# A change to a kernel

A Trainium2 kernel in Tile for eight cores. Each change is traced through the code before it is run; then its result is given, and at the end why.

## The inputs

From the reference program:

~~~python
kernel_name = 'mk_prb_d1_jaxref_r4_629cec'
~~~

The reference program's inputs, by name, type and shape, before any split over the cores:

~~~text
L0_attn_x: bfloat16 [2, 2048, 256]
L0_attn_W_dq: bfloat16 [256, 64]
L0_attn_W_uq: bfloat16 [64, 256]
L0_attn_W_dkv: bfloat16 [256, 64]
L0_attn_W_uk: bfloat16 [64, 256]
L0_attn_W_uv: bfloat16 [64, 256]
L0_attn_W_o: bfloat16 [256, 256]
L0_ffn_ln1_w: bfloat16 [256]
L0_ffn_ln1_b: bfloat16 [256]
L0_ffn_q_w: bfloat16 [256, 256]
L0_ffn_q_b: bfloat16 [256]
L0_ffn_k_w: bfloat16 [256, 256]
L0_ffn_k_b: bfloat16 [256]
L0_ffn_v_w: bfloat16 [256, 256]
L0_ffn_v_b: bfloat16 [256]
L0_ffn_o_w: bfloat16 [256, 256]
L0_ffn_o_b: bfloat16 [256]
L0_ffn_ln2_w: bfloat16 [256]
L0_ffn_ln2_b: bfloat16 [256]
L0_ffn_router_w: bfloat16 [256, 16]
L0_ffn_fc1_w: bfloat16 [16, 256, 1024]
L0_ffn_fc1_b: bfloat16 [16, 1024]
L0_ffn_fc2_w: bfloat16 [16, 1024, 256]
L0_ffn_fc2_b: bfloat16 [16, 256]
~~~

## The kernel

This version passes the check below. Parts that the changes do not touch are left out, as marked.

~~~python
import numpy as np
import ml_dtypes
import concourse.bass as bass
from concourse import mybir
from concourse.kernels.custom_comms.mesh import tile_mesh_allgather_device, tile_mesh_alltoall_device
BF = mybir.dt.bfloat16
F32 = mybir.dt.float32
I32 = mybir.dt.int32
U32 = mybir.dt.uint32
AF = mybir.ActivationFunctionType
ALU = mybir.AluOpType
AX = mybir.AxisListType
# ... lines 13 to 28 left out
def _tables():
    bf = ml_dtypes.bfloat16
    t = {}
    t["ident"] = np.eye(128).astype(bf)
    t["identf"] = np.eye(128).astype(np.float32)
    c = np.eye(256) - 1.0 / 256
    t["cmat"] = np.ascontiguousarray(c.reshape(2, 128, 256).transpose(1, 0, 2)).astype(bf)
    p = np.arange(128)
    idn2 = np.zeros((128, 2, 128), np.float32)
    msk2 = np.zeros((128, 2, 128), np.float32)
    for h in range(2):
        q = (p % 64) + 64 * h
        idn2[p, h, q] = 1
        msk2[:, h, :] = np.where(p[None, :] > q[:, None], NEG, 0.0)
    t["idn2"] = idn2.astype(bf)
    t["msk2"] = msk2.astype(bf)
    mskt = np.zeros((128, 2, 128), np.float32)
    for h in range(2):
        mskt[:, h, :] = np.where(p[None, :] < ((p % 64) + 64 * h)[:, None], NEG, 0.0)
    t["mskt"] = mskt.astype(bf)
# ... lines 49 to 51 left out
    m5 = np.stack([eq(b), eq(b) & lt(q), eq(b) & eq(q), eq(b) & eq(q) & lt(j), lt(b), np.ones((128, 128), bool)], 1)
    t["rmat"] = m5.astype(np.float32).astype(bf)
    percore = np.zeros((8, 128, 12), np.float32)
    for c in range(8):
        percore[c, :, 0:8] = np.arange(8)[None, :] < c
        percore[c, :, 8:12] = c * 512 + np.arange(4)[None, :] * 128 + p[:, None]
    t["percore"] = percore
    t["iota"] = np.tile(np.stack([np.arange(16), np.arange(16) * 512.0], 0)[None], (128, 1, 1)).astype(np.float32)
    return t
def kernel(tc, ins, outs):
    nc = tc.nc
    out = outs[0]
    g = {k[3:]: v for k, v in ins.items()}
    pid = nc.partition_id()
    tb = {k: nc.inline_tensor(v, name="tbl_" + k) for k, v in _tables().items()}
    from contextlib import ExitStack
    es = ExitStack()
    with es:
        cst = es.enter_context(tc.sbuf_pool(name="cst", bufs=1))
        wk = es.enter_context(tc.sbuf_pool(name="wk", bufs=2))
        pp = es.enter_context(tc.sbuf_pool(name="pp", bufs=4))
        ps = es.enter_context(tc.psum_pool(name="ps", bufs=2))
        dr = es.enter_context(tc.tile_pool(name="dr", bufs=1, space=bass.MemoryType.DRAM))
        def st_tile(shape=None, dtype=F32):
            return ps.tile(shape or [128, 512], dtype, tag="st", name="st", bufs=3)
        def mx_tile():
            return ps.tile([128, 2, 512], F32, tag="mx", name="mx", bufs=2)
        def pv_tile():
            return ps.tile([128, 512], F32, tag="pv", name="pv", bufs=1)
        def const(name, shape, dtype, src, eng=None):
            t = cst.tile(shape, dtype, name=name)
            (eng or nc.sync).dma_start(out=t[:], in_=src)
# ... lines 84 to 94 left out
        for n, k in enumerate(("q", "k", "v")):
            nc.scalar.dma_start(out=wqkv[:, :, n, :], in_=g[f"ffn_{k}_w"].rearrange("(h p) c -> p h c", p=128))
        ln1 = cst.tile([128, 2, 2], BF, name="ln1")
        with nc.allow_non_contiguous_dma(reason="small vectors"):
# ... lines 99 to 108 left out
        bcast = lambda v, n: v.rearrange("(o n) -> o n", o=1).broadcast_to([128, n])
        bB = cst.tile([128, 192], BF, name="bB")
        for n, k in enumerate(("q", "k", "v")):
            nc.scalar.dma_start(out=bB[:, 64 * n : 64 * n + 64], in_=bcast(g[f"ffn_{k}_b"], 64))
        idn2 = const("idn2", [128, 2, 128], BF, tb["idn2"][:, :, :])
        msk2 = const("msk2", [128, 2, 128], BF, tb["msk2"][:, :, :])
        mskt = const("mskt", [128, 2, 128], BF, tb["mskt"][:, :, :])
# ... lines 116 to 119 left out
        for n in range(2):
            z = cst.tile([128, 4, 2, 2, 4, 64], BF, name=f"zb{n}")
            nc.gpsimd.memset(z[:], 0.0)
            nc.gpsimd.memset(z[:, :, :, 1, :, 32:33].rearrange("p t a h o -> p (t a) (h o)"), 1.0)
            Zb.append(z)
        whl = cst.tile([128, 2, 2, 384], BF, name="whl")
        lnf = cst.tile([128, 2, 2], F32, name="lnf")
        nc.vector.tensor_scalar(out=lnf[:, 0, :], in0=ln1[:, 0, :], scalar1=0.25, scalar2=None, op0=ALU.mult)
        nc.vector.tensor_copy(out=lnf[:, 1, :], in_=ln1[:, 0, :])
        wTp = st_tile([128, 2, 512], BF)
        for h in range(2):
            nc.tensor.transpose(wTp[:, 0, h * 128 : h * 128 + 128], wdd[:, h, :], ident[:])
        wT = cst.tile([128, 2, 128], BF, name="wT")
        nc.scalar.copy(out=wT[:], in_=wTp[:, 0, 0:256].rearrange("p (h c) -> p h c", h=2))
        mq = st_tile()
        for h in range(2):
            nc.tensor.matmul(mq[:, h * 64 : h * 64 + 64], wT[0:64, h, :], wu[0:64, 0, :], start=True, stop=True)
        mk = st_tile()
        for h in range(2):
            nc.tensor.matmul(mk[:, h * 128 : h * 128 + 128], wT[64:128, h, :], wu[64:128, :, :].rearrange("p a c -> p (a c)"), start=True, stop=True)
        for h in range(2):
            for lo, hi, src, k in ((0, 64, wqkv[:, h, 0, :], 0), (64, 192, wqkv[:, h, 1:3, :].rearrange("p n c -> p (n c)"), 1)):
                nc.vector.tensor_scalar(out=whl[:, 0, h, lo:hi], in0=src, scalar1=lnf[:, k, h : h + 1], scalar2=None, op0=ALU.mult)
                nc.vector.scalar_tensor_tensor(out=whl[:, 1, h, lo:hi], in0=src, scalar=lnf[:, k, h : h + 1], in1=whl[:, 0, h, lo:hi], op0=ALU.mult, op1=ALU.subtract)
        for src, lo, w, sc in ((mq, 192, 64, 0.25), (mk, 256, 128, 1.0)):
            sv = src[:, 0 : 2 * w].rearrange("p (h c) -> p h c", h=2)
            nc.scalar.activation(out=whl[:, 0, :, lo : lo + w], in_=sv, func=AF.Copy, scale=sc)
            nc.vector.scalar_tensor_tensor(out=whl[:, 1, :, lo : lo + w], in0=sv, scalar=sc, in1=whl[:, 0, :, lo : lo + w], op0=ALU.mult, op1=ALU.subtract)
        wc = cst.tile([128, 2, 2, 384], BF, name="wc")
        for ho in range(2):
            m = st_tile()
            n = 0
            for hl in range(2):
                for hi in range(2):
                    nc.tensor.matmul(m[:, 0:384], cmat[:, hi, ho * 128 : ho * 128 + 128], whl[:, hl, hi, :], start=n == 0, stop=n == 3)
                    n += 1
            nc.scalar.copy(out=wc[:, 0, ho, :], in_=m[:, 0:384])
            nc.vector.tensor_tensor(out=wc[:, 1, ho, :], in0=m[:, 0:384], in1=wc[:, 0, ho, :], op=ALU.subtract)
        lnb = cst.tile([128, 2, 128], BF, name="lnb")
        for h in range(2):
            nc.gpsimd.tensor_copy(out=lnb[:, h, :], in_=ln1[:, 1, h : h + 1].to_broadcast([128, 128]))
        bias = cst.tile([128, 192], F32, name="bias")
        m = st_tile()
        for h in range(2):
            nc.tensor.matmul(m[:, 0:192], lnb[:, h, :], wqkv[:, h, :, :].rearrange("p n c -> p (n c)"), start=h == 0, stop=h == 1)
        nc.vector.tensor_tensor(out=bias[:], in0=m[:, 0:192], in1=bB[:], op=ALU.add)
        nc.vector.tensor_scalar(out=bias[:, 0:64], in0=bias[:, 0:64], scalar1=0.25, scalar2=None, op0=ALU.mult)
        QT = {}
        KT = {}
        VV = []
        for c in range(4):
            for a in range(2):
                QT[a, c] = cst.tile([128, 2, 512], BF, name=f"qt{a}{c}")
                KT[a, c] = cst.tile([128, 2, 512], BF, name=f"kt{a}{c}")
            v = cst.tile([128, 2, 4, 4, 32], BF, name=f"vv{c}")
# ... lines 175 to 192 stand in the diff
            rr = wk.tile([128, 2, 4], F32, name="rr", tag="rr", bufs=2)
# ... lines 194 to 254 stand in the diff
                for pair in range(2):
                    r = hh * 8 + pair * 4
                    nc.sync.dma_start(
# ... lines 258 to 299 stand in the diff
                    nc.tensor.transpose(
                        tp[:, half, 64 * b : 64 * b + 64],
# ... lines 302 to 310 stand in the diff
        obB = const("obB", [128, 256], BF, bcast(g["ffn_o_b"], 256), nc.gpsimd)
        w2B = const("w2B", [128, 256], BF, bcast(g["ffn_ln2_w"], 256), nc.gpsimd)
        b2B = const("b2B", [128, 256], BF, bcast(g["ffn_ln2_b"], 256), nc.gpsimd)
        rmat = const("rmat", [128, 6, 128], BF, tb["rmat"][:, :, :])
        iot = const("iot", [128, 2, 16], F32, tb["iota"][:, :, :])
        pc = const("pc", [128, 12], F32, tb["percore"][bass.ds(pid, 1), :, :].rearrange("o p c -> (o p) c"))
        x_own = cst.tile([128, 4, 256], BF, name="x_own")
        xv = g["attn_x"].rearrange("b (i q s j) d -> b i q s j d", i=4, q=4, s=8)
        for i in range(4):
            for b in range(2):
                for q in range(4):
                    nc.sync.dma_start(
                        out=x_own[64 * b + 16 * q : 64 * b + 16 * q + 16, i, :],
                        in_=xv[b, i, q, bass.ds(pid, 1), :, :].rearrange("o j d -> (o j) d"),
                    )
        base = [cst.tile([128, 256], F32, name=f"base{i}") for i in range(4)]
        mvo = cst.tile([128, 4, 2], F32, name="mvo")
        def rsqrt(out_, var):
            n = var.shape[1]
# ... lines 330 to 425 stand in the diff
            mm(1, Tb[:].rearrange("p i e -> p (i e)"))
            for r in range(8):
                mm(2, mr[:, r, :])
# ... lines 429 to 479 stand in the diff
            nc.sync.dma_start(out=fc1[:, e], in_=g["ffn_fc1_w"][e].rearrange("(h p) f -> p h f", p=128))
            nc.sync.dma_start(out=fc2[:, e], in_=g["ffn_fc2_w"][e].rearrange("(f p) d -> p f d", p=128))
        f1r = const("f1r", [16, 128], BF, g["ffn_fc1_b"].rearrange("e (f p) -> (e f) p", p=128))
        b2E = cst.tile([128, 2, 256], BF, name="b2E")
        for e in range(2):
            nc.gpsimd.dma_start(out=b2E[:, e, :], in_=g["ffn_fc2_b"][e : e + 1, :].broadcast_to([128, 256]))
        b2S = cst.tile([128, 2, 256], F32, name="b2S")
        nc.gpsimd.tensor_scalar(out=b2S[:], in0=b2E[:], scalar1=0.8, scalar2=None, op0=ALU.mult)
        tp = st_tile([128, 1024], BF)
        nc.tensor.transpose(tp[:, 0:16], f1r[:], ident[0:16, 0:16])
        f1b = cst.tile([128, 16], F32, name="f1b")
        nc.vector.tensor_copy(out=f1b[:], in_=tp[:, 0:16])
        eall = dr.tile([8, 2, 128, 4, 256], BF, name="eall")
        def experts(idu):
# ... lines 494 to 499 stand in the diff
                )
# ... lines 501 to 542 stand in the diff
            for b in range(2):
                for q in range(4):
# ... lines 545 to 567 stand in the diff
~~~

## The check

Each version is built for the chip and then run in the instruction-level simulator with its race detector on. The run must end, and the outputs must be finite and agree with the reference within bounds. A version can fail by a data race, a semaphore race, a deadlock, NaN or inf, wrong values, a read of memory that it has not written, or a refusal by the build. The simulator fills memory that was never written with NaN and refuses most reads of bytes that still belong to an earlier tile. Tile gives a tile its slot at its first write; tiles of one tag take their slots in the order in which the code first writes them, while other ready work may be reordered; a deadlock over slots is found when the kernel is built. The race detector takes semaphore waits and drains, with what follows from them, as order. Queue order serves between TensorE's matmuls and transposes, except in the row-tile case below; on another engine it does not order a compute instruction's write after an earlier compute instruction's read, whatever the distance. It also counts as data races, when nothing orders them, two engines on one PSUM bank and 32-partition quadrant, reads included; two matmuls from different row tiles of one tiling mode into one bank and quadrant; and two Pool instructions in which different Q7 cores both read or both write the same 16 partitions, the cores being counted from each operand's start partition. A wait on an engine's compute instruction covers its earlier compute instructions. Most reads of SBUF or PSUM bytes last written under another tensor's name are refused, padding included.

## Change 1, to the kernel above

~~~diff
--- before.py
+++ after.py
@@ -175,18 +175,102 @@
             nc.gpsimd.memset(v[:], 0.0)
             nc.gpsimd.memset(v[:, :, :, :, 16:17].rearrange("p a k h o -> p (a k) (h o)"), 1.0)
             VV.append(v)
+        clk = {"PE": 14.0, "ACT": 14.0, "DVE": 14.0, "POOL": 14.0}
+        free = {"st": [0.0] * 3, "mx": [0.0] * 2, "pt": [0.0] * 3, "pv": [0.0]}
+        events = {}
+        tasks = []
+        now = [14.0]
+        HOP = 0.2
+        class Task:
+            def __init__(self, gen, ready, prio):
+                self.gen, self.ready, self.prio = gen, ready, prio
+                self.step = None
+                self.done = False
+                self.pull()
+            def pull(self):
+                nxt = next(self.gen, None)
+                if nxt is None:
+                    self.done = True
+                    return
+                self.step = nxt
+        def fork(gen, prio=1, delay=0.0):
+            tasks.append((gen, now[0] + HOP + delay, prio))
+        def run(gens):
+            live = [Task(gen, 14.0, prio) for gen, prio in gens]
+            def adopt():
+                while tasks:
+                    gen, ready, prio = tasks.pop(0)
+                    t = Task(gen, ready, prio)
+                    if not t.done:
+                        live.append(t)
+            adopt()
+            while True:
+                live = [t for t in live if not t.done]
+                if not live:
+                    break
+                best = None
+                for n, t in enumerate(live):
+                    eng, cost = t.step[0], t.step[1]
+                    if eng == "EVT":
+                        if cost not in events:
+                            continue
+                        start = max(t.ready, events[cost])
+                        key = (start, -1, start, n)
+                    else:
+                        start = max(clk[eng], t.ready + (t.step[3] if len(t.step) > 3 else 0.0))
+                        ok = True
+                        for r, k in (t.step[2] if len(t.step) > 2 else {}).items():
+                            if k > 0:
+                                if len(free[r]) < k:
+                                    ok = False
+                                    break
+                                start = max(start, sorted(free[r])[k - 1])
+                        if not ok:
+                            continue
+                        key = (start, t.prio, t.ready, n)
+                    if best is None or key < best[0]:
+                        best = (key, t, start)
+                assert best is not None, [t.step for t in live]
+                _, t, start = best
+                eng, cost = t.step[0], t.step[1]
+                if eng == "EVT":
+                    t.ready = start
+                    now[0] = start - HOP
+                    t.pull()
+                else:
+                    end = start + cost
+                    clk[eng] = end
+                    for r, k in (t.step[2] if len(t.step) > 2 else {}).items():
+                        if k > 0:
+                            free[r] = sorted(free[r])[k:]
+                        else:
+                            free[r] += [end + HOP] * -k
+                    t.ready = end + HOP
+                    now[0] = end
+                    t.pull()
+                adopt()
+        def signal(name, delay=0.0):
+            events[name] = now[0] + HOP + delay
+        def act(n):
+            return 0.051 + 0.000833 * n
+        def dve(n):
+            return 0.064 + 0.001042 * n
         def project(c):
             xT = wk.tile([128, 2, 512], BF, name="xT", tag="xT", bufs=2)
+            yield "PE", 0.5, {"st": 1}
             t = st_tile([128, 2, 512], BF)
             for half in range(2):
                 for k in range(4):
                     nc.tensor.transpose(t[:, half, k * 128 : k * 128 + 128], x_tok[:, 4 * c + k, half * 128 : half * 128 + 128], ident[:])
+            yield "ACT", act(1024), {"st": -1}
             nc.scalar.copy(out=xT[:], in_=t[:])
             mv = wk.tile([128, 4, 2], F32, name="mv", tag="mv", bufs=2)
             for k in range(4):
+                yield "DVE", 0.41
                 bs = wk.tile([128, 6], F32, name="bs", tag="bs", bufs=4)
                 nc.vector.bn_stats(out=bs[:], in_=x_tok[:, 4 * c + k, :])
                 nc.vector.bn_aggr(out=mv[:, k, :], in_=bs[:])
+            yield "POOL", 2.2
             ve = wk.tile([128, 2, 4], F32, name="ve", tag="ve", bufs=2)
             nc.gpsimd.tensor_scalar(out=ve[:, 0, :], in0=mv[:, :, 1], scalar1=1.0 + EPS, scalar2=EPS * EPS, op0=ALU.mult, op1=ALU.add)
             nc.gpsimd.tensor_scalar(out=ve[:, 1, :], in0=mv[:, :, 1], scalar1=EPS, scalar2=None, op0=ALU.add)
@@ -194,61 +278,96 @@
             nc.gpsimd.tensor_tensor(out=rr[:], in0=ve[:], in1=halfc[:].rearrange("p (a b) -> p a b", a=2), op=ALU.pow)
             tq = wk.tile([128, 4, 2, 3, 64], F32, name="tq", tag="tq", bufs=2)
             z = Zb[c % 2]
+            def assemble(a, sl, first):
+                for qk in range(2):
+                    src = tq[:, sl, a, qk, :].rearrange("p t (h c) -> p t h c", h=4)
+                    zz = z[:, sl, a, qk]
+                    lo, hi2 = ((16, 48), (48, 16))[qk]
+                    n = sl.stop - sl.start
+                    yield "POOL", 0.1 + 0.17 * n
+                    nc.gpsimd.tensor_copy(out=zz[:, :, :, 0:16], in_=src)
+                    nc.gpsimd.tensor_copy(out=zz[:, :, :, hi2 : hi2 + 16], in_=zz[:, :, :, 0:16])
+                    if first:
+                        yield "DVE", 0.15
+                        nc.vector.tensor_tensor(out=zz[:, :, :, lo : lo + 16], in0=src, in1=zz[:, :, :, 0:16], op=ALU.subtract)
+                    else:
+                        yield "POOL", 0.1 + 0.15 * n
+                        nc.gpsimd.tensor_tensor(out=zz[:, :, :, lo : lo + 16], in0=src, in1=zz[:, :, :, 0:16], op=ALU.subtract)
             for k in range(4):
+                yield "PE", 0.7, {"st": 1}
                 m = st_tile()
                 n = 0
                 for hl in range(2):
                     for h in range(2):
                         nc.tensor.matmul(m[:, 0:384], xT[:, h, k * 128 : k * 128 + 128], wc[:, hl, h, :], start=n == 0, stop=n == 3)
                         n += 1
+                yield "DVE", 0.27
                 nc.vector.scalar_tensor_tensor(
                     out=tq[:, k, 0].rearrange("p n c -> p (n c)"), in0=m[:, 0:192], scalar=rr[:, 0, k : k + 1], in1=bias[:], op0=ALU.mult, op1=ALU.add
                 )
+                yield "ACT", 0.22, {"st": -1}
                 nc.scalar.activation(out=tq[:, k, 1].rearrange("p n c -> p (n c)"), in_=m[:, 192:384], func=AF.Copy, scale=rr[:, 1, k : k + 1])
-            groups = [(slice(k, k + 1), a) for a in range(2) for k in range(4)] if c == 0 else [(slice(0, 4), a) for a in range(2)]
-            for sl, a in groups:
+                if c == 0:
+                    yield from assemble(0, slice(k, k + 1), True)
+            for a in range(2):
+                if c > 0 or a == 1:
+                    yield from assemble(a, slice(0, 4), False)
                 for qk in range(2):
-                    src = tq[:, sl, a, qk, :].rearrange("p t (h c) -> p t h c", h=4)
-                    zz = z[:, sl, a, qk]
-                    lo, hi2 = ((16, 48), (48, 16))[qk]
-                    nc.gpsimd.tensor_copy(out=zz[:, :, :, 0:16], in_=src)
-                    nc.gpsimd.tensor_copy(out=zz[:, :, :, hi2 : hi2 + 16], in_=zz[:, :, :, 0:16])
-                    (nc.vector if c == 0 and a == 0 else nc.gpsimd).tensor_tensor(out=zz[:, :, :, lo : lo + 16], in0=src, in1=zz[:, :, :, 0:16], op=ALU.subtract)
-            for a in range(2):
-                for qk in range(2):
+                    yield "PE", 0.5, {"st": 1}
                     t = st_tile([128, 2, 512], BF)
                     for k in range(4):
                         for pair in range(2):
                             nc.tensor.transpose(t[:, pair, k * 128 : k * 128 + 128], z[:, k, a, qk, 2 * pair : 2 * pair + 2, :].rearrange("p h c -> p (h c)"), ident[:])
                     dst = (QT, KT)[qk][a, c]
                     if c == 0 and a == 0 and qk == 1:
+                        yield "DVE", 0.6, {"st": -1}
                         nc.vector.tensor_copy(out=dst[:], in_=t[:])
                     else:
+                        yield "ACT", act(1024), {"st": -1}
                         nc.scalar.copy(out=dst[:], in_=t[:])
+                signal(("qk", a, c))
+                yield "POOL", 0.34
                 nc.gpsimd.tensor_copy(
                     out=VV[c][:, a, :, :, 0:16], in_=tq[:, :, a, 2, :].rearrange("p t (h c) -> p t h c", h=4)
                 )
-        def row_max(a, i):
-            qt_ = QT[a, i]
-            mp = wk.tile([128, 2, 8, i + 1], F32, name="mp", tag=f"mp{i}", bufs=2)
-            for qt in range(4):
-                for pair in range(2):
-                    for j in range(i + 1):
-                        w = 512 if j < i else 128 * (qt + 1)
-                        m = mx_tile()
-                        for hh in range(2):
-                            sl = slice(64 * hh, 64 * hh + 64)
-                            nc.tensor.matmul(m[:, hh, 0:w], qt_[sl, pair, qt * 128 : qt * 128 + 128], KT[a, j][sl, pair, 0:w], start=True, stop=j < i)
-                        if j == i:
-                            for h in range(2):
-                                for hh in range(2):
-                                    sl = slice(64 * hh, 64 * hh + 64)
-                                    nc.tensor.matmul(m[:, hh, w - 128 : w], idn2[sl, h, :], msk2[sl, h, :], start=False, stop=h == 1)
-                        nc.vector.tensor_reduce(out=mp[:, :, pair * 4 + qt, j], in_=m[:, :, 0:w], axis=AX.X, op=ALU.max)
+                signal(("v", a, c))
+            signal(("proj", c))
+        def maxima(order):
+            for a, i in order:
+                for j in range(i + 1):
+                    yield "EVT", ("qk", a, j)
+                qt_ = QT[a, i]
+                mp = wk.tile([128, 2, 8, i + 1], F32, name="mp", tag=f"mp{i}", bufs=2)
+                left = [8 * (i + 1)]
+                def reduce_(m, w, col, j, a=a, i=i, mp=mp, qt_=qt_, left=left):
+                    yield "DVE", dve(2 * w), {"mx": -1}
+                    nc.vector.tensor_reduce(out=mp[:, :, col, j], in_=m[:, :, 0:w], axis=AX.X, op=ALU.max)
+                    left[0] -= 1
+                    if left[0] == 0:
+                        fork(finish_max(a, i, mp, qt_), 0)
+                for qt in range(4):
+                    for pair in range(2):
+                        for j in range(i + 1):
+                            w = 512 if j < i else 128 * (qt + 1)
+                            yield "PE", 0.1 + w / 2000.0, {"mx": 1}
+                            m = mx_tile()
+                            for hh in range(2):
+                                sl = slice(64 * hh, 64 * hh + 64)
+                                nc.tensor.matmul(m[:, hh, 0:w], qt_[sl, pair, qt * 128 : qt * 128 + 128], KT[a, j][sl, pair, 0:w], start=True, stop=j < i)
+                            if j == i:
+                                for h in range(2):
+                                    for hh in range(2):
+                                        sl = slice(64 * hh, 64 * hh + 64)
+                                        nc.tensor.matmul(m[:, hh, w - 128 : w], idn2[sl, h, :], msk2[sl, h, :], start=False, stop=h == 1)
+                            fork(reduce_(m, w, pair * 4 + qt, j), 1)
+        def finish_max(a, i, mp, qt_):
+            yield "DVE", 0.1 + 0.0167 * (i + 1)
             nm = wk.tile([128, 16], BF, name="nm", tag="nm", bufs=2)
             nc.vector.tensor_reduce(out=nm[:], in_=mp[:].rearrange("p a b j -> p (a b) j"), axis=AX.X, op=ALU.max, negate=True)
+            yield "PE", 0.15, {"st": 1}
             tp = st_tile([128, 1024], BF)
             nc.tensor.transpose(tp[0:16, 0:128], nm[:], ident[:])
+            yield "DVE", 0.15, {"st": -1}
             mr = wk.tile([16, 128], BF, name="mr", tag="mr", bufs=2)
             nc.vector.tensor_copy(out=mr[:], in_=tp[0:16, 0:128])
             for hh in range(2):
@@ -258,42 +377,80 @@
                         out=qt_[32 + 64 * hh : 33 + 64 * hh, pair, :].rearrange("o (q c) -> o q c", q=4),
                         in_=mr[r : r + 4, :],
                     )
-        def DEP(after, before):
-            tc.add_manual_dep(after.ins, before.ins.name, mybir.DependencyInfo(mybir.DependencyClass.NoSync, mybir.DependencyReason.DATA), reason="batch")
-        def attend(a, i):
-            qt_ = QT[a, i]
-            acc = pv_tile()
-            nk = 4 * i + 4
-            for m_ in range(nk):
-                j, kk = m_ // 4, m_ % 4
-                o = 128 * kk if j == i else 0
-                pt = pp.tile([128, 4, 512], BF, name="pt2", tag="pt2", bufs=3)
-                for h in range(4):
-                    pair, hh = h // 2, h % 2
-                    sl = slice(64 * hh, 64 * hh + 64)
-                    st = st_tile()
-                    nc.tensor.matmul(st[:, o:512], KT[a, j][sl, pair, kk * 128 : kk * 128 + 128], qt_[sl, pair, o:512], start=True, stop=j < i)
-                    if j == i:
-                        for hf in range(2):
-                            nc.tensor.matmul(st[:, o : o + 128], idn2[sl, hf, :], mskt[sl, hf, :], start=False, stop=hf == 1)
-                    e = nc.scalar.activation(out=pt[:, h, o:512], in_=st[:, o:512], func=AF.Exp)
-                for h in range(4):
-                    mm = nc.tensor.matmul(acc[32 * h : 32 * h + 32, o:512], VV[j][:, a, kk, h, :], pt[:, h, o:512], start=m_ == 0, stop=m_ == nk - 1)
-                    DEP(mm, e)
+            signal(("m", a, i), 2.4)
+        def attention(order):
+            for a, i in order:
+                yield "EVT", ("m", a, i)
+                for j in range(i + 1):
+                    yield "EVT", ("v", a, j)
+                qt_ = QT[a, i]
+                nk = 4 * i + 4
+                acc = None
+                box = {"left": nk}
+                for m_ in range(nk):
+                    j, kk = m_ // 4, m_ % 4
+                    o = 128 * kk if j == i else 0
+                    pt = None
+                    cell = {"left": 4}
+                    def softmax(h, st, pt, o, cell, weigh):
+                        yield "ACT", act(512 - o), {"st": -1}
+                        nc.scalar.activation(out=pt[:, h, o:512], in_=st[:, o:512], func=AF.Exp)
+                        cell["left"] -= 1
+                        if cell["left"] == 0:
+                            fork(weigh, 0)
+                    def weigh(acc, m_, j, kk, o, pt, box, a=a, i=i, nk=nk):
+                        yield "PE", 0.25 + (512 - o) / 2400.0, {"pt": -1}
+                        for h in range(4):
+                            nc.tensor.matmul(acc[32 * h : 32 * h + 32, o:512], VV[j][:, a, kk, h, :], pt[:, h, o:512], start=m_ == 0, stop=m_ == nk - 1)
+                        box["left"] -= 1
+                        if box["left"] == 0:
+                            fork(collect(a, i, acc), 0)
+                    for pair in range(2):
+                        need = {"st": 2}
+                        if pair == 0:
+                            need["pt"] = 1
+                            if m_ == 0:
+                                need["pv"] = 1
+                        yield "PE", 0.1 + (512 - o) / 2000.0, need
+                        if acc is None:
+                            acc = pv_tile()
+                        if pair == 0:
+                            pt = pp.tile([128, 4, 512], BF, name="pt2", tag="pt2", bufs=3)
+                            wg = weigh(acc, m_, j, kk, o, pt, box)
+                        sts = []
+                        for hh in range(2):
+                            sl = slice(64 * hh, 64 * hh + 64)
+                            st = st_tile()
+                            nc.tensor.matmul(st[:, o:512], KT[a, j][sl, pair, kk * 128 : kk * 128 + 128], qt_[sl, pair, o:512], start=True, stop=j < i)
+                            sts.append(st)
+                        if j == i:
+                            for hf in range(2):
+                                for hh in range(2):
+                                    sl = slice(64 * hh, 64 * hh + 64)
+                                    nc.tensor.matmul(sts[hh][:, o : o + 128], idn2[sl, hf, :], mskt[sl, hf, :], start=False, stop=hf == 1)
+                        for hh in range(2):
+                            fork(softmax(2 * pair + hh, sts[hh], pt, o, cell, wg), 1)
+        def collect(a, i, acc):
+            yield "ACT", act(512), {"pv": -1}
             accs = wk.tile([128, 512], F32, name="accs", tag="accs", bufs=2)
             nc.scalar.copy(out=accs[:], in_=acc[:])
+            yield "PE", 0.9, {"st": 1}
             tp = st_tile([128, 4, 4, 32])
             for qt in range(4):
                 nc.tensor.transpose(tp[:, qt, :, :].rearrange("p a b -> p (a b)"), accs[:, qt * 128 : qt * 128 + 128], identf[:])
             tv = tp[:].rearrange("p q h c -> p (q h) c")
+            yield "DVE", 0.15
             rec = wk.tile([128, 16], F32, name="rec", tag="rec", bufs=2)
             nc.vector.reciprocal(out=rec[:], in_=tv[:, :, 16])
+            yield "DVE", dve(256), {"st": -1}
             ctx = wk.tile([128, 4, 64], BF, name="ctx", tag="ctx", bufs=2)
             nc.vector.tensor_tensor(
                 out=ctx[:].rearrange("p q (h c) -> p (q h) c", h=4), in0=tv[:, :, 0:16], in1=rec[:].unsqueeze(2).broadcast_to([128, 16, 16]), op=ALU.mult
             )
+            yield "POOL", 2.5
             rcv = wk.tile([64, 8, 64], BF, name="rcv", tag="rcv", bufs=2)
             tile_mesh_alltoall_device(tc, rcv[:], ctx[:], "R (S j) q c -> S (q j) R c", replica_groups=GROUPS)
+            yield "PE", 0.3, {"st": 1}, 0.5
             tp = st_tile([128, 2, 512], BF)
             for half in range(2):
                 for b in range(2):
@@ -302,9 +459,14 @@
                         rcv[:, 4 * b + 2 * half : 4 * b + 2 * half + 2, :].rearrange("p r c -> p (r c)"),
                         ident[0:64, 0:64],
                     )
+            yield "DVE", 0.3, {"st": -1}
             ctxT = wk.tile([128, 2, 128], BF, name="ctxT", tag="ctxT", bufs=2)
             nc.vector.tensor_copy(out=ctxT[:], in_=tp[:, :, 0:128])
-            return ctxT
+            if a == 0:
+                yield from after_first(i, ctxT)
+            else:
+                yield "EVT", "moe"
+                yield from finish(i, ctxT)
         ow = const("ow", [128, 2, 256], BF, g["ffn_o_w"].rearrange("(h p) c -> p h c", p=128))
         wo = const("wo", [128, 2, 256], BF, g["attn_W_o"].rearrange("(h p) c -> p h c", p=128))
         rw = const("rw", [128, 2, 16], BF, g["ffn_router_w"].rearrange("(h p) c -> p h c", p=128))
@@ -330,96 +492,134 @@
             tmp = wk.tile([128, 4], F32, name="rsq", tag="rsq", bufs=2)
             nc.gpsimd.tensor_scalar(out=tmp[:, 0:n], in0=var, scalar1=EPS, scalar2=None, op0=ALU.add)
             nc.gpsimd.tensor_tensor(out=out_, in0=tmp[:, 0:n], in1=halfc[:, 0:n], op=ALU.pow)
-        for i in range(4):
-            bs = wk.tile([128, 6], F32, name="bs", tag="bs", bufs=4)
-            nc.vector.bn_stats(out=bs[:], in_=x_own[:, i, :])
-            nc.vector.bn_aggr(out=mvo[:, i, :], in_=bs[:])
         ro = cst.tile([128, 4], F32, name="ro")
-        rsqrt(ro[:], mvo[:, :, 1])
-        for i in range(4):
-            nc.gpsimd.tensor_scalar(out=base[i][:], in0=x_own[:, i, :], scalar1=mvo[:, i, 0:1], scalar2=ro[:, i : i + 1], op0=ALU.subtract, op1=ALU.mult)
-            nc.gpsimd.tensor_tensor(out=base[i][:], in0=base[i][:], in1=obB[:], op=ALU.add)
+        def own_rows():
+            for c in range(4):
+                yield "EVT", ("proj", c)
+            for i in range(4):
+                yield "DVE", 0.41
+                bs = wk.tile([128, 6], F32, name="bs", tag="bs", bufs=4)
+                nc.vector.bn_stats(out=bs[:], in_=x_own[:, i, :])
+                nc.vector.bn_aggr(out=mvo[:, i, :], in_=bs[:])
+            yield "POOL", 1.5
+            rsqrt(ro[:], mvo[:, :, 1])
+            for i in range(4):
+                yield "POOL", 1.0
+                nc.gpsimd.tensor_scalar(out=base[i][:], in0=x_own[:, i, :], scalar1=mvo[:, i, 0:1], scalar2=ro[:, i : i + 1], op0=ALU.subtract, op1=ALU.mult)
+                nc.gpsimd.tensor_tensor(out=base[i][:], in0=base[i][:], in1=obB[:], op=ALU.add)
+                signal(("base", i))
         xt_all = dr.tile([8, 4, 128, 256], BF, name="xt_all")
         xtb = [cst.tile([128, 256], BF, name=f"xtb{i}") for i in range(4)]
         msk = cst.tile([128, 4, 2, 16], BF, name="msk")
         mskf = cst.tile([128, 4, 2, 16], F32, name="mskf")
         gts = cst.tile([128, 4, 2], F32, name="gts")
         def after_first(i, ctxT):
+            yield "EVT", ("base", i)
+            yield "PE", 0.35, {"st": 1}
             m = st_tile()
             for half in range(2):
                 nc.tensor.matmul(m[:, 0:256], ctxT[:, half, :], ow[:, half, :], start=half == 0, stop=half == 1)
+            yield "DVE", 0.35, {"st": -1}
             nc.vector.tensor_tensor(out=base[i][:], in0=m[:, 0:256], in1=base[i][:], op=ALU.add)
+            yield "DVE", 0.5
             bs = wk.tile([128, 6], F32, name="bs", tag="bs", bufs=4)
             mv2 = wk.tile([128, 2], F32, name="mv2", tag="mv2", bufs=2)
             r2 = wk.tile([128, 1], F32, name="r2", tag="r2", bufs=2)
             nc.vector.bn_stats(out=bs[:], in_=base[i][:])
             nc.vector.bn_aggr(out=mv2[:], in_=bs[:])
+            yield "POOL", 0.7
             rsqrt(r2[:], mv2[:, 1:2])
+            yield "DVE", 0.35
             xt = wk.tile([128, 256], F32, name="xt", tag="xt", bufs=2)
             nc.vector.tensor_scalar(out=xt[:], in0=base[i][:], scalar1=mv2[:, 0:1], scalar2=r2[:], op0=ALU.subtract, op1=ALU.mult)
+            yield "POOL", 2.3
             nc.gpsimd.tensor_tensor(out=xt[:], in0=xt[:], in1=w2B[:], op=ALU.mult)
             nc.gpsimd.tensor_tensor(out=xt[:], in0=xt[:], in1=b2B[:], op=ALU.add)
             nc.gpsimd.tensor_copy(out=xtb[i][:], in_=xt[:])
             xlo = wk.tile([128, 256], BF, name="xlo", tag="xlo", bufs=2)
             nc.gpsimd.tensor_tensor(out=xlo[:], in0=xt[:], in1=xtb[i][:], op=ALU.subtract)
+            yield "PE", 0.35, {"st": 1}
             tp = st_tile([128, 2, 2, 128], BF)
             for hl, s in enumerate((xtb[i], xlo)):
                 for half in range(2):
                     nc.tensor.transpose(tp[:, hl, half, :], s[:, half * 128 : half * 128 + 128], ident[:])
             xtT = wk.tile([128, 2, 2, 128], BF, name="xtT", tag="xtT", bufs=2)
-            nc.vector.tensor_copy(out=xtT[:], in_=tp[:])
+            yield "ACT", act(512), {"st": -1}
+            nc.scalar.copy(out=xtT[:], in_=tp[:])
+            yield "PE", 0.3, {"st": 1}
             m = st_tile()
             n = 0
             for hl in range(2):
                 for half in range(2):
                     nc.tensor.matmul(m[:, 0:16], xtT[:, hl, half, :], rw[:, half, :], start=n == 0, stop=n == 3)
                     n += 1
+            yield "DVE", 0.1, {"st": -1}
             lg = wk.tile([128, 16], F32, name="lg", tag="lg", bufs=2)
             nc.vector.tensor_copy(out=lg[:], in_=m[:, 0:16])
+            yield "DVE", 0.1
             v8 = wk.tile([128, 8], F32, name="v8", tag="v8", bufs=2)
             i8 = wk.tile([128, 8], U32, name="i8", tag="i8", bufs=2)
             nc.vector.max(out=v8[:], in_=lg[:])
+            yield "DVE", 0.1
             nc.vector.max_index(out=i8[:], in_max=v8[:], in_values=lg[:])
+            yield "DVE", 0.1
             if8 = wk.tile([128, 2], F32, name="if8", tag="if8", bufs=2)
             nc.vector.tensor_copy(out=if8[:], in_=i8[:, 0:2])
+            yield "DVE", 0.2
             for k in range(2):
                 nc.vector.tensor_scalar(out=mskf[:, i, k, :], in0=iot[:, 0, :], scalar1=if8[:, k : k + 1], scalar2=None, op0=ALU.is_equal)
             nc.vector.tensor_copy(out=msk[:, i], in_=mskf[:, i])
+            yield "DVE", 0.1
             nmx = wk.tile([128, 1], F32, name="nmx", tag="nmx", bufs=2)
             nc.vector.tensor_scalar(out=nmx[:], in0=v8[:, 0:1], scalar1=-1.0, scalar2=None, op0=ALU.mult)
+            yield "ACT", 0.6
             ex = wk.tile([128, 16], F32, name="ex", tag="ex", bufs=2)
             sm = wk.tile([128, 1], F32, name="sm", tag="sm", bufs=2)
             nc.scalar.activation(out=ex[:], in_=lg[:], func=AF.Exp, bias=nmx[:], accum_out=sm[:])
             e2 = wk.tile([128, 2], F32, name="e2", tag="e2", bufs=2)
             nc.scalar.activation(out=e2[:], in_=v8[:, 0:2], func=AF.Exp, bias=nmx[:])
+            yield "DVE", 0.1
             rc = wk.tile([128, 1], F32, name="rc", tag="rc", bufs=2)
             nc.vector.reciprocal(out=rc[:], in_=sm[:])
+            yield "DVE", 0.1
             nc.vector.tensor_scalar(out=gts[:, i, :], in0=e2[:], scalar1=rc[:], scalar2=None, op0=ALU.mult)
+            yield "POOL", 3.0
             tile_mesh_allgather_device(tc, xt_all[:, i, :, :], xtb[i][:], "R p d -> S R p d", replica_groups=GROUPS)
+            routed[0] += 1
+            if routed[0] == 4:
+                yield from route()
+        routed = [0]
         idt = dr.tile([8192, 1], I32, name="idt")
         zer = cst.tile([128, 64], I32, name="zer")
         nc.gpsimd.memset(zer[:], 0)
         nc.sync.dma_start(out=idt[:].rearrange("(p n) o -> p (n o)", p=128), in_=zer[:])
+        tid = cst.tile([128, 4], I32, name="tid")
+        nc.gpsimd.tensor_copy(out=tid[:], in_=pc[:, 8:12])
         idx2 = cst.tile([128, 4, 2], U32, name="idx2")
         def route():
+            yield "POOL", 2.5
             mall = cst.tile([128, 8, 128], BF, name="mall")
             tile_mesh_allgather_device(tc, mall[:], msk[:].rearrange("p i k e -> p (i k e)"), "R p f -> S p R f", replica_groups=GROUPS)
+            yield "DVE", 1.2
             T = cst.tile([128, 4, 32], F32, name="T")
             nc.vector.tensor_reduce(out=T[:].rearrange("p i e -> p (i e)"), in_=mall[:].rearrange("p r f -> p f r"), axis=AX.X, op=ALU.add)
             ET = cst.tile([128, 5, 32], BF, name="ET")
+            yield "DVE", 1.2
             Tb = cst.tile([128, 4, 32], BF, name="Tb")
             nc.vector.tensor_copy(out=Tb[:], in_=T[:])
             nc.vector.memset(ET[:, 0, :], 0.0)
             for i in range(4):
                 nc.vector.tensor_tensor(out=ET[:, i + 1, :], in0=ET[:, i, :], in1=T[:, i, :], op=ALU.add)
+            yield "POOL", 1.5
             mr = cst.tile([128, 8, 128], BF, name="mallr")
-            nc.vector.tensor_tensor(out=mr[:], in0=mall[:], in1=pc[:, 0:8].unsqueeze(2).broadcast_to([128, 8, 128]), op=ALU.mult)
+            nc.gpsimd.tensor_tensor(out=mr[:], in0=mall[:], in1=pc[:, 0:8].unsqueeze(2).broadcast_to([128, 8, 128]), op=ALU.mult)
             tot = cst.tile([128, 4, 2, 16], BF, name="tot")
             tot1 = cst.tile([128, 4, 2, 16], BF, name="tot1")
             nc.vector.memset(tot1[:], 0.0)
             for i in range(4):
                 nc.vector.tensor_copy(out=tot[:, i].rearrange("p k e -> p (k e)"), in_=ET[:, 4, :])
                 nc.vector.tensor_copy(out=tot1[:, i, 1, :], in_=ET[:, 4, 0:16])
+            yield "PE", 0.9, {"st": 1}
             lp = st_tile()
             mm = lambda w, r, first=False, last=False: nc.tensor.matmul(lp[:, 0:128], rmat[:, w, :], r, start=first, stop=last)
             mm(0, ET[:, 0:4, :].rearrange("p i e -> p (i e)"), first=True)
@@ -429,51 +629,74 @@
             mm(3, msk[:].rearrange("p i k e -> p (i k e)"))
             mm(4, tot[:].rearrange("p i k e -> p (i k e)"))
             mm(5, tot1[:].rearrange("p i k e -> p (i k e)"), last=True)
+            yield "DVE", 0.2, {"st": -1}
             lm = cst.tile([128, 8, 16], F32, name="lm")
             mf = mskf[:].rearrange("p i k e -> p (i k) e")
             nc.vector.tensor_tensor(out=lm[:], in0=lp[:, 0:128].rearrange("p (a e) -> p a e", e=16), in1=mf, op=ALU.mult)
+            yield "DVE", 0.2
             slot = cst.tile([128, 8], F32, name="slot")
             nc.vector.tensor_reduce(out=slot[:], in_=lm[:], axis=AX.X, op=ALU.add)
+            yield "DVE", 0.2
             nc.vector.tensor_tensor(out=lm[:], in0=mf, in1=iot[:, 1, :].unsqueeze(1).broadcast_to([128, 8, 16]), op=ALU.mult)
+            yield "DVE", 0.2
             eb = cst.tile([128, 8], F32, name="eb")
             nc.vector.tensor_reduce(out=eb[:], in_=lm[:], axis=AX.X, op=ALU.add)
+            yield "DVE", 0.15
             keep = cst.tile([128, 8], F32, name="keep")
             nc.vector.tensor_scalar(out=keep[:], in0=slot[:], scalar1=512.0, scalar2=None, op0=ALU.is_lt)
+            yield "DVE", 0.15
             pos = cst.tile([128, 8], F32, name="pos")
             nc.vector.tensor_tensor(out=pos[:], in0=slot[:], in1=eb[:], op=ALU.add)
-            gk = cst.tile([128, 8], F32, name="gk")
-            nc.vector.tensor_tensor(out=gk[:], in0=gts[:].rearrange("p i k -> p (i k)"), in1=keep[:], op=ALU.mult)
-            gv = gk[:].rearrange("p (i k) -> p i k", k=2)
-            den = cst.tile([128, 4], F32, name="den")
-            nc.vector.tensor_tensor(out=den[:], in0=gv[:, :, 0], in1=gv[:, :, 1], op=ALU.add)
-            nc.vector.tensor_scalar(out=den[:], in0=den[:], scalar1=float(np.finfo(np.float32).eps), scalar2=None, op0=ALU.max)
-            nc.vector.reciprocal(out=den[:], in_=den[:])
-            gate = cst.tile([128, 4, 2], F32, name="gate")
-            nc.vector.tensor_tensor(out=gate[:], in0=gv, in1=den[:].unsqueeze(2).broadcast_to([128, 4, 2]), op=ALU.mult)
+            yield "DVE", 0.15
             drop = cst.tile([128, 8], F32, name="drop")
             nc.vector.tensor_scalar(out=drop[:], in0=keep[:], scalar1=-16384.0, scalar2=16384.0, op0=ALU.mult, op1=ALU.add)
             nc.vector.tensor_tensor(out=drop[:], in0=drop[:], in1=pos[:], op=ALU.add)
+            yield "DVE", 0.15
             sidx = cst.tile([128, 8], U32, name="sidx")
             nc.vector.tensor_copy(out=sidx[:], in_=drop[:])
-            nc.vector.tensor_scalar(out=pos[:], in0=pos[:], scalar1=8191.0, scalar2=None, op0=ALU.min)
-            nc.vector.tensor_copy(out=idx2[:].rearrange("p i k -> p (i k)"), in_=pos[:])
-            tid = cst.tile([128, 4], I32, name="tid")
-            nc.vector.tensor_copy(out=tid[:], in_=pc[:, 8:12])
+            fork(gates(pos, keep), 2)
+            yield "POOL", 9.0
             for i in range(4):
                 for k in range(2):
                     nc.gpsimd.indirect_dma_start(
                         out=idt[:], out_offset=bass.IndirectOffsetOnAxis(ap=sidx[:, 2 * i + k : 2 * i + k + 1], axis=0),
                         in_=tid[:, i : i + 1], in_offset=None, bounds_check=8191, oob_is_err=False,
                     )
+            yield "POOL", 2.5, {}, 2.0
             idr = cst.tile([128, 8, 2, 4], I32, name="idr")
             tile_mesh_alltoall_device(tc, idr[:], idt[:].rearrange("n o -> (n o)"), "R (S e p s) -> S p R e s", {"S": 8, "e": 2, "p": 128, "s": 4}, replica_groups=GROUPS)
+            yield "DVE", 0.2
             idf = cst.tile([128, 8, 8], F32, name="idf")
             nc.vector.tensor_copy(out=idf[:], in_=idr[:].rearrange("p r e s -> p r (e s)"))
+            yield "DVE", 0.2
             ids = cst.tile([128, 8], F32, name="ids")
             nc.vector.tensor_reduce(out=ids[:], in_=idf[:].rearrange("p r n -> p n r"), axis=AX.X, op=ALU.add)
+            yield "DVE", 0.1
             idu = cst.tile([128, 8], U32, name="idu")
             nc.vector.tensor_copy(out=idu[:], in_=ids[:])
-            return gate, idu
+            yield from experts(idu)
+        gate_box = []
+        def gates(pos, keep):
+            yield "DVE", 0.1
+            nc.vector.tensor_scalar(out=pos[:], in0=pos[:], scalar1=8191.0, scalar2=None, op0=ALU.min)
+            yield "DVE", 0.1
+            nc.vector.tensor_copy(out=idx2[:].rearrange("p i k -> p (i k)"), in_=pos[:])
+            yield "DVE", 0.15
+            gk = cst.tile([128, 8], F32, name="gk")
+            nc.vector.tensor_tensor(out=gk[:], in0=gts[:].rearrange("p i k -> p (i k)"), in1=keep[:], op=ALU.mult)
+            gv = gk[:].rearrange("p (i k) -> p i k", k=2)
+            yield "DVE", 0.15
+            den = cst.tile([128, 4], F32, name="den")
+            nc.vector.tensor_tensor(out=den[:], in0=gv[:, :, 0], in1=gv[:, :, 1], op=ALU.add)
+            yield "DVE", 0.15
+            nc.vector.tensor_scalar(out=den[:], in0=den[:], scalar1=float(np.finfo(np.float32).eps), scalar2=None, op0=ALU.max)
+            yield "DVE", 0.15
+            nc.vector.reciprocal(out=den[:], in_=den[:])
+            yield "DVE", 0.15
+            gate = cst.tile([128, 4, 2], F32, name="gate")
+            nc.vector.tensor_tensor(out=gate[:], in0=gv, in1=den[:].unsqueeze(2).broadcast_to([128, 4, 2]), op=ALU.mult)
+            gate_box.append(gate)
+            signal("gates")
         fc1 = cst.tile([128, 2, 2, 1024], BF, name="fc1")
         fc2 = cst.tile([128, 2, 8, 256], BF, name="fc2")
         for e in range(2):
@@ -494,6 +717,7 @@
             xg = cst.tile([128, 8, 256], BF, name="xg")
             rows = xt_all[:].rearrange("r i p d -> (r i p) d")
             for t in range(8):
+                yield "POOL", 1.1
                 nc.gpsimd.indirect_dma_start(
                     out=xg[:, t, :], out_offset=None, in_=rows, in_offset=bass.IndirectOffsetOnAxis(ap=idu[:, t : t + 1], axis=0),
                     bounds_check=4095, oob_is_err=False,
@@ -501,42 +725,66 @@
             xgT = cst.tile([128, 2, 2, 512], BF, name="xgT")
             for e in range(2):
                 for half in range(2):
+                    yield "PE", 0.3, {"st": 1}, 2.0 if e + half == 0 else 0.0
                     tp = st_tile([128, 1024], BF)
                     for s in range(4):
                         nc.tensor.transpose(tp[:, s * 128 : s * 128 + 128], xg[:, 4 * e + s, half * 128 : half * 128 + 128], ident[:])
+                    yield "ACT", act(512), {"st": -1}
                     nc.scalar.copy(out=xgT[:, e, half, :], in_=tp[:, 0:512])
             hTs = [cst.tile([128, 8, 512], BF, name=f"hT{e}", tag=("shA", "shB")[e]) for e in range(2)]
             for e in range(2):
                 for f in range(8):
+                    yield "PE", 0.45, {"st": 1}
                     m = st_tile()
                     for half in range(2):
                         nc.tensor.matmul(m[:], fc1[:, e, half, f * 128 : f * 128 + 128], xgT[:, e, half, :], start=half == 0, stop=half == 1)
-                    nc.scalar.activation(out=hTs[e][:, f, :], in_=m[:], func=AF.Gelu, bias=f1b[:, 8 * e + f : 8 * e + f + 1])
+                    fork(gelu(e, f, m, hTs), 0)
+            yield "EVT", "gelu"
             eo = cst.tile([128, 2, 4, 256], BF, name="eo")
             for e in range(2):
                 for s in range(4):
+                    yield "PE", 1.0, {"st": 1}
                     m = st_tile()
                     for f in range(8):
                         nc.tensor.matmul(m[:, 0:256], hTs[e][:, f, s * 128 : s * 128 + 128], fc2[:, e, f, :], start=f == 0, stop=f == 7)
+                    yield "DVE", 0.35, {"st": -1}
                     nc.vector.scalar_tensor_tensor(out=eo[:, e, s, :], in0=m[:, 0:256], scalar=0.8, in1=b2S[:, e, :], op0=ALU.mult, op1=ALU.add)
+            yield "POOL", 5.0
             tile_mesh_allgather_device(tc, eall[:], eo[:], "R p e s d -> S R e p s d", replica_groups=GROUPS)
-        def combine(gate):
+            yield from combine()
+        gcount = [0]
+        def gelu(e, f, m, hTs):
+            yield "ACT", act(512), {"st": -1}
+            nc.scalar.activation(out=hTs[e][:, f, :], in_=m[:], func=AF.Gelu, bias=f1b[:, 8 * e + f : 8 * e + f + 1])
+            gcount[0] += 1
+            if gcount[0] == 16:
+                signal("gelu")
+        def combine():
+            yield "EVT", "gates"
+            gate = gate_box[0]
             rows = eall[:].rearrange("r e p s d -> (r e p s) d")
             for i in range(4):
                 for k in range(2):
+                    yield "POOL", 1.1
                     y = wk.tile([128, 256], BF, name="yg", tag="yg", bufs=4)
                     nc.gpsimd.indirect_dma_start(
                         out=y[:], out_offset=None, in_=rows, in_offset=bass.IndirectOffsetOnAxis(ap=idx2[:, i, k : k + 1], axis=0),
                         bounds_check=8191, oob_is_err=False,
                     )
+                    yield "DVE", 0.35, {}, 2.0
                     nc.vector.scalar_tensor_tensor(out=base[i][:], in0=y[:], scalar=gate[:, i, k : k + 1], in1=base[i][:], op0=ALU.mult, op1=ALU.add)
-                nc.vector.tensor_tensor(out=base[i][:], in0=base[i][:], in1=x_own[:, i, :], op=ALU.add)
+                yield "POOL", 0.65
+                nc.gpsimd.tensor_tensor(out=base[i][:], in0=base[i][:], in1=x_own[:, i, :], op=ALU.add)
+            signal("moe")
         def finish(i, ctxT):
+            yield "PE", 0.35, {"st": 1}
             m = st_tile()
             for half in range(2):
                 nc.tensor.matmul(m[:, 0:256], ctxT[:, half, :], wo[:, half, :], start=half == 0, stop=half == 1)
+            yield "DVE", 0.35, {"st": -1}
             fo = wk.tile([128, 256], BF, name="fo", tag="fo", bufs=2)
             nc.vector.tensor_tensor(out=fo[:], in0=m[:, 0:256], in1=base[i][:], op=ALU.add)
+            yield "POOL", 2.5
             fa = wk.tile([128, 8, 256], BF, name="fa", tag="fa", bufs=2)
             tile_mesh_allgather_device(tc, fa[:], fo[:], "R p d -> S p R d", replica_groups=GROUPS)
             ov = out[:, :, :].rearrange("b (i q s j) d -> b i q j s d", i=4, q=4, s=8)
@@ -545,23 +793,9 @@
                     p0 = 64 * b + 16 * q
                     nc.sync.dma_start(out=ov[b, i, q], in_=fa[p0 : p0 + 16, :, :])
         order = [(0, 0), (0, 1), (0, 2), (0, 3), (1, 3), (1, 2), (1, 1), (1, 0)]
-        gate = idu = None
-        project(0)
-        row_max(0, 0)
-        for n, (a, i) in enumerate(order):
-            if a == 0 and i < 3:
-                project(i + 1)
-                row_max(0, i + 1)
-            ct = attend(a, i)
-            if a == 0:
-                after_first(i, ct)
-                if i == 3:
-                    gate, idu = route()
-                    row_max(1, 3)
-            else:
-                if i == 3:
-                    experts(idu)
-                    combine(gate)
-                finish(i, ct)
-            if a == 1 and i > 0:
-                row_max(1, i - 1)
+        def projections():
+            for c in range(4):
+                yield from project(c)
+        ET_ = mybir.EngineType
+        with tc.manual_schedule(engines={ET_.PE, ET_.Activation, ET_.DVE, ET_.Pool}):
+            run([(projections(), 0), (own_rows(), 2), (maxima(order), 1), (attention(order), 1)])
~~~

### Trace

1. The hunks in order.
   - Hunk 1 adds a host-side list scheduler (`clk`, `free`, `events`, `run`, `fork`, `signal`). Its slot counts cover `st` 3, `mx` 2, `pt` 3 and `pv` 1. `project` becomes a generator.
   - Hunk 2 moves the Z assembly into `assemble`, turns `row_max` into `maxima` plus `finish_max`, and leaves tags `mp`, `nm`, `mr` alone.
   - Hunk 3 turns `attend` into `attention`, `softmax`, `weigh`, `collect`, and removes `DEP`.
   - Hunk 4 ends `collect` with `after_first`, or with a wait on event "moe" followed by `finish`; tag `ctxT` keeps `bufs=2`.
   - Hunk 5 adds `own_rows`, moves the `xtT` copy to ACT, moves `mr` to Pool, and calls `route` from the fourth `after_first`.
   - Hunk 6 splits off `gates`; `experts` follows `route`.
   - Hunk 7 makes `gelu` and `combine` tasks and signals "moe".
   - Hunk 8 runs it all under `tc.manual_schedule(engines={PE, Activation, DVE, Pool})`, so these four engines keep the emitted order.

2. Engine legality of the moved operations. The `xtT` copy on `nc.scalar` reads PSUM `tp`, which ScalarE may do. `nc.gpsimd.tensor_tensor(out=mr...)` reads `mall` and `pc`, both SBUF. `base[i] += x_own` on Pool is SBUF only. `tid` is now copied on Pool from `pc`, which is loaded earlier by `const("pc", ...)`. The Trainium skill's PSUM page bars GpSimd from PSUM, and no moved operand is there.

3. Do the new reads have writers? `gate_box[0]` is read after `yield "EVT", "gates"`, which is signalled after `gate` is written and appended. `idx2` is written in `gates` before that signal. `routed`, `gcount` and `gate_box` are bound before any generator runs, since `run` is called last. `xgT`, `hTs` and `eo` keep their writers ahead of their readers: `eo` matmuls wait for "gelu", set at the sixteenth activation. These close.

4. Do the modelled PSUM slots balance? In attention each pair takes `{"st": 2}`, allocates two `st_tile()`, and each `softmax` returns one. `pt` is taken at pair 0 and returned in `weigh`. `pv` is taken at m_ = 0 and returned at the `accs` copy. In `maxima` each `mx` is returned by its reduction. In `project` `st` is taken at the matmul and returned at the ACT read, after the DVE read. Each later allocation is emitted after the release that it counts on, so an emitted instruction needs only earlier ones here. Bank use is `st` 3 + `mx` 2×2 + `pv` 1 = 8, the eight banks.

5. `weigh` has lost `DEP(mm, e)`. That edge was NoSync and an ordering hint. `weigh` is forked only when `cell["left"]` reaches 0, after all four exps have been emitted, and the read of `pt` is a tracked dependency. It closes.

6. Which tags does the scheduler not count? All `wk` tags, with two slots mostly, and the `cst` tags, with one slot each. `accs`, `rec`, `ctx` and `rcv` are each read within the same `collect` by its next steps. `mp{i}` has at most two tiles, for a = 0 and 1. `ctxT` differs: its reader sits in `after_first` or in `finish`. For a = 0 the only event is ("base", i), needing no later attention. For a = 1 the code is `yield "EVT", "moe"` and then `yield from finish(i, ctxT)`.

7. Question: can a third a = 1 `ctxT` be written before `finish(3)` has been emitted? The order is (1,3), (1,2), (1,1), (1,0). The `attention` generator does not wait on "moe"; only the forked `collect` does. So (1,3) writes one slot and (1,2) the other, and both park at "moe". The copy of (1,1) takes the tag a third time.

8. Costs by the model's own numbers. ACT per full key block is 4 × (0.051 + 0.000833·512) ≈ 1.9 µs, and the four diagonal blocks take ≈ 5.1. Attention with i = 3 is 12·1.9 + 5.1 ≈ 28, i = 2 ≈ 20, i = 1 ≈ 13. DVE maxima cost 1.13 per full block: i = 3 is 24·1.13 + 8·0.73 ≈ 33, i = 2 ≈ 24, i = 1 ≈ 15. Let T be the end of maxima (0,3). Maxima of (1,3), (1,2), (1,1) end near T+33, T+57, T+72, later by what other DVE work takes. The (1,1) attention therefore ends around T+90 and its `ctxT` copy comes around T+100.

9. The time of "moe". Attention (0,3) ends near T+30. `collect` adds about 7 and `after_first` about 14 with hops. `route` adds about 25 (Pool 9.0, two collectives, the 2.0 delay). `experts` adds Pool 8.8, then transposes ≈ 6, sixteen matmuls ≥ 7.2, eight serial `eo` steps of about 1.7 ≈ 14, and Pool 5.0, about 42 in all. `combine` is serial: eight times 1.1 + 2.0 + 0.35 with hops ≈ 30, plus four adds. The total is near T+30+7+14+25+42+34 ≈ T+150. Contention with attention delays both sides; the gap of roughly 50 µs is large against it.

10. What the emitted streams then hold. DVE carries `nc.vector.tensor_copy(out=ctxT[:], ...)` for (1,1) before the remaining DVE work of `experts` or `combine`. That copy needs a slot whose reader is the matmul `ctxT[:, half, :]` with `wo` in `finish(3)`, emitted on PE after "moe".

11. Could PE reach that matmul anyway, since its own data does not need "moe"? Its PE predecessors include `eo` matmuls or, at the latest, `collect(1, 0)`: the transpose of `rcv` waits for the all-to-all of `ctx`, which waits for DVE `rec` and `ctx`. Those DVE instructions stand behind the blocked copy in the fixed order. So DVE waits on PE and PE on DVE: a cycle. Were (1,0) collected after "moe", `finish(3)` could precede it, but step 9 puts (1,0) a few microseconds after (1,1).

12. The former text escaped this because `finish(i, ct)` directly followed each `attend(1, i)`, so one a = 1 `ctxT` was live. Nothing in the diff raises `bufs=2` or counts `ctxT` in `free`. `fo` and `fa` come after "moe" and are consumed at once.

13. Weighing: no race or unwritten read emerged. The slot cycle on `ctxT` depends only on an ordering that the cost model fixes with a wide margin, and slot deadlocks are found while building. The forecast is a deadlock over the `ctxT` slots.

Verdict before the run: it deadlocks (chance of passing: 8 in 100).

### Result

The version deadlocked.

~~~text
concourse.bass_interp.DeadlockException: Deadlock detected!
Tile ctxT_4103 (needed by I-4104, InstTensorCopy from kernel.py::464) is waiting for a slot of tag 'ctxT' (without tag= or offset=, a tile's tag is its name) of pool 'wk' (bufs=2); all of that tag's slots are held by ctxT_3452, ctxT_3727.
If the tiles on a line above must be live at the same time, raise bufs= for their tag or give some of them another tag.
Core 0, ins I-4145, InstTensorScalarPtr from kernel.py::775 deadlocked waiting for instruction I-4104, InstTensorCopy from kernel.py::464 to start in instruction I-4145
Core 0, ins I-4172, InstReciprocal from kernel.py::444 deadlocked waiting for instruction I-4145, InstTensorScalarPtr from kernel.py::775 to start in instruction I-4172
Core 0, ins I-4174, InstTensorTensor from kernel.py::447 deadlocked waiting for instruction I-4172, InstReciprocal from kernel.py::444 to complete in instruction I-4174
Core 0, ins I-4175, InstTensorScalarPtr from kernel.py::775 deadlocked waiting for instruction I-4145, InstTensorScalarPtr from kernel.py::775 to complete in instruction I-4175
Core 0, ins I-4175, InstTensorScalarPtr from kernel.py::775 deadlocked waiting for instruction I-4174, InstTensorTensor from kernel.py::447 to start in instruction I-4175
Core 0, ins I-4181, InstRemoteDMABroadcastHostgenTriggerAnt from custom_comms/mesh.py::144 deadlocked waiting for instruction I-4174, InstTensorTensor from kernel.py::447 to complete in instruction I-4181
Core 0, ins I-4182, InstRemoteWaitInc from custom_comms/mesh.py::156 deadlocked waiting for instruction I-4181, InstRemoteDMABroadcastHostgenTriggerAnt from custom_comms/mesh.py::144 to complete in instruction I-4182
Core 0, ins I-4183, InstTensorTensor from kernel.py::777 deadlocked waiting for instruction I-4175, InstTensorScalarPtr from kernel.py::775 to complete in instruction I-4183
[cut]
~~~

## Trying a fix

Steps 6, 7 and 10 found this fault. The message names it: `ctxT_4103`, needed by the copy I-4104, waits while `ctxT_3452` and `ctxT_3727` hold both slots of `bufs=2`. The reciprocal I-4172 of a later `collect` stands among the `combine` instructions, so (1,0) parks too: four slots hold all four.

~~~diff
--- before.py
+++ after.py
@@ -461,5 +461,5 @@
                     )
             yield "DVE", 0.3, {"st": -1}
-            ctxT = wk.tile([128, 2, 128], BF, name="ctxT", tag="ctxT", bufs=2)
+            ctxT = wk.tile([128, 2, 128], BF, name="ctxT", tag="ctxT", bufs=4)
             nc.vector.tensor_copy(out=ctxT[:], in_=tp[:, :, 0:128])
             if a == 0:
~~~

Four slots hold every a = 1 `ctxT` until "moe", and the a = 0 tiles are freed by `after_first`, which needs none of them. The two more slots cost 2 × 512 bytes per partition; the printed tiles seem to leave room. After "moe" four `finish` tasks share two slots of `fo` and `fa`, but their readers need no later write. A slot or remote-semaphore fault hidden behind this one is the main risk. Chance of passing: 82 in 100.

The patched version passed the check.

The run confirms that four `ctxT` slots end the deadlock and that no second fault shows behind it in the check; the patched version was not run on a chip. It does not show that four slots are needed: that (1,0) writes its `ctxT` before "moe" is inferred from its reciprocal standing among the `combine` instructions, and three slots were not tried. It does not confirm that the margins in `fo`, `fa` or SBUF space would outlast further changes. The patch cures the fault for the check, adds no order and gives up no overlap, only 1,024 more bytes per partition.

## Why change 1 failed

The rule that decides is that a tile's first write waits for a slot of its tag until the last use of an earlier holder; the message states the wait. Under `tc.manual_schedule` a blocked write on one of the listed engines also blocks what follows it on its engine in the region. The printed lines of the message show the chain from the copy through DVE to the collective; the PE side, where the matmul of `finish(3)` stands behind the blocked work, is read from the code. Before the change, `finish(i, ct)` was written before the next `attend(1, ...)`, so one a = 1 `ctxT` was live at a time.

On a chip. The build stops while the instructions are being ordered, so no program exists and nothing reaches a chip.

The trace in hindsight. The forecast was right, by the right cause. Step 7 decided it, with steps 10 and 11 closing the cycle.

Step 9's "the gap of roughly 50 µs" rests on the model's costs; the message shows that `combine` had reached its DVE work around the third copy, so the gap in the emitted order was likely smaller. Step 11's "step 9 puts (1,0) a few microseconds after (1,1)" cites the wrong step: the nearest figure is step 8's 5.1 for four diagonal blocks. Its order on DVE is borne out by the message.

Step 12's "directly followed each `attend(1, i)`" is false for i = 3, where `experts(idu)` and `combine(gate)` stood between; its conclusion still holds. Step 1 counts eight hunks where the diff has nine: its hunks 7 and 8 are the eighth and ninth, and it leaves out the seventh, which adds a yield in `experts`. Steps 2 to 5 found no second fault, and the patched version shows none in the simulator.

To carry over. When a hand-made schedule lets tasks park at an event between a tile's write and its only reader, count how many tiles of that tag can be live before the event, and compare it with `bufs`, including tags that the schedule's own slot accounting leaves out.
